# A change to a kernel

A Trainium2 kernel in Tile. Each change is traced through the code before it is run; then its result is given, and at the end why.

## The kernel

This version passes the check below. Parts that the changes do not touch are left out, as marked.

~~~python
from contextlib import ExitStack
import concourse.bass as bass
import concourse.tile as tile
from concourse import mybir
from concourse._compat import with_exitstack
from concourse.masks import make_identity
F32 = mybir.dt.float32
BF16 = mybir.dt.bfloat16
AF = mybir.ActivationFunctionType
ALU = mybir.AluOpType
AX = mybir.AxisListType
PSUM = bass.MemoryType.PSUM
P = 128
D = 128
S = 256
NH = 16
HD = 8
NG = 4
NJ = 4
FF = 512
NE = 8
EPS = 1e-5
SCALE = HD ** -0.5
NEG = -1e30
LAG = 13
V_BUFS = 4
QK_BUFS = 4
AHEAD = 7
COLS = ["ln1_g", "ln1_b", "lnx_g", "lnx_b", "ln2_g", "ln2_b", "bq", "bk", "bqx", "bkx", "bv", "bvx"]
C_FC = len(COLS)
C_B1 = C_FC + FF // P
NCOL = C_B1 + 2 * (NE + 1)
R_BO, R_BOX, R_BM, R_SC = 0, D, 2 * D, 3 * D
R_GB = R_SC + S
NROW = R_GB + NE
@with_exitstack
def transformer_moe_kernel(ctx: ExitStack, tc: tile.TileContext, ins, out: bass.AP):
    nc = tc.nc
    x_in = ins["x"]
    NT = x_in.shape[0] // P
    NB = NT // 2
    const = ctx.enter_context(tc.tile_pool(name="const", bufs=1))
    h_all = const.tile([P, NT, D], F32, name="h_all")
    xv = x_in.rearrange("(n p) d -> p n d", p=P)
    cols = const.tile([P, NCOL], F32, name="cols")
    nc.scalar.dma_start(out=cols, in_=ins["cols"])
    rows = const.tile([P, NROW], F32, name="rows")
    def weight(name, shape, src, eng):
        t = const.tile(shape, F32, name=name)
        eng.dma_start(out=t, in_=src)
        return t
# ... lines 52 to 58 left out
    def col(i):
        return cols[:, i : i + 1]
    c_of = {n: col(i) for i, n in enumerate(COLS)}
    def row(at, n):
        return rows[:, at : at + n]
    ident = const.tile([P, P], F32, name="ident")
    make_identity(nc, ident)
    ident_b = const.tile([P, P], BF16, name="ident_b")
    make_identity(nc, ident_b)
    nhalf = const.tile([P, 4], F32, name="nhalf")
    nc.gpsimd.memset(nhalf, -0.5)
    strips = const.tile([P, 9 * P + 2 * 32], BF16, name="strips")
# ... lines 71 to 74 left out
    q_spare = {cross: const.tile([HD, S], BF16, name=f"q_spare{int(cross)}") for cross in (False, True)}
    k_spare = const.tile([HD, 3, S], BF16, name="k_spare")
    parts = const.tile([1, 3, S], BF16, name="parts")
    mod32 = const.tile([P, 3 * NJ], F32, name="mod32")
    div32 = const.tile([P, 4], F32, name="div32")
    pick = const.tile([P, NJ, P], BF16, name="pick")
    def spares():
        for cross, t in q_spare.items():
            nc.gpsimd.memset(t, 0.0)
            nc.gpsimd.affine_select(out=t, in_=t, compare_op=ALU.is_ge, fill=NEG, base=2 * cross,
                                    pattern=[[1, S]], channel_multiplier=-32)
        nc.gpsimd.memset(q_spare[True][0:1], 1.0)
        nc.gpsimd.memset(k_spare, 0.0)
        first = k_spare[:, 0, :]
        nc.gpsimd.memset(first, 1.0)
        nc.gpsimd.affine_select(out=first, in_=first, compare_op=ALU.is_ge, fill=0.0, base=0,
                                pattern=[[1, S]], channel_multiplier=-32)
        nc.gpsimd.affine_select(out=first, in_=first, compare_op=ALU.is_ge, fill=0.0, base=31,
                                pattern=[[-1, S]], channel_multiplier=32)
    def diagonals():
        nc.gpsimd.memset(strips[0:32], 0.0)
        for t, n, base in ((eye, 4, 0), (eye_q[True], 5, -2)):
            nc.gpsimd.affine_select(out=t[0:32], in_=t[0:32], compare_op=ALU.not_equal, fill=1.0, base=base,
                                    pattern=[[32, n], [-1, P]], channel_multiplier=1)
        for t, m in ((tri_q, 1), (tri_k, -1)):
            nc.gpsimd.affine_select(out=t[0:32], in_=t[0:32], compare_op=ALU.is_ge, fill=NEG, base=0,
                                    pattern=[[-m, 32]], channel_multiplier=m)
        for g in range(1, NG):
            nc.sync.dma_start(out=strips[32 * g : 32 * g + 32], in_=strips[0:32])
    def logit_parts():
        left = const.tile([1, S], F32, name="left")
        nc.vector.tensor_scalar(left, rows[0:1, R_SC : R_SC + S], -3e38, None, ALU.max)
        for i in range(3):
            nc.vector.tensor_copy(parts[:, i, :], left)
            if i < 2:
                nc.vector.tensor_tensor(left, left, parts[:, i, :], ALU.subtract)
    def picks():
        nc.vector.tensor_reduce(
            mod32, ident.rearrange("p (t r) -> p r t", r=32)[:, 0 : 3 * NJ, :], AX.X, ALU.add)
        nc.vector.tensor_reduce(div32, ident.rearrange("p (t r) -> p t r", r=32), AX.X, ALU.add)
        pick_j = const.tile([P, NJ], F32, name="pick_j")
        nc.vector.tensor_reduce(pick_j, mod32.rearrange("p (t j) -> p j t", j=NJ), AX.X, ALU.add)
        nc.vector.tensor_copy(pick, pick_j.unsqueeze(2).to_broadcast([P, NJ, P]))
    bqs = const.tile([P, 2], F32, name="bqs")
    nc.vector.tensor_scalar(bqs[:, 0:1], c_of["bq"], SCALE, None, ALU.mult)
    nc.vector.tensor_scalar(bqs[:, 1:2], c_of["bqx"], SCALE, None, ALU.mult)
    ps = ctx.enter_context(tc.tile_pool(name="ps", bufs=8, space=PSUM))
    def bank(name):
        return ps.tile([P, 512], F32, tag="ps", name=name)
    out_bias = {cross: const.tile([P, 1, D], F32, name=f"out_bias{int(cross)}") for cross in (False, True)}
    def out_biases():
        for cross, name, w, at in ((False, "bv", wo, R_BO), (True, "bvx", wox, R_BOX)):
            wide = const.tile([P, P], F32, name=f"{name}_wide")
            nc.vector.tensor_copy(wide, c_of[name].to_broadcast([P, P]))
            pb = bank("pb")
            nc.tensor.matmul(pb[:, 0:D], lhsT=wide, rhs=w, start=True, stop=True)
            nc.vector.tensor_tensor(out_bias[cross][:, 0, :], pb[:, 0:D], row(at, D), ALU.add)
    def moments(pool, srcs, tag):
        n = len(srcs)
        st = pool.tile([P, n, 6], F32, tag=f"st{tag}", name="st")
        mv = pool.tile([P, n, 2], F32, tag=f"mv{tag}", name="mv")
        for i, s in enumerate(srcs):
            nc.vector.bn_stats(st[:, i, :], s)
            nc.vector.bn_aggr(mv[:, i, :], st[:, i, :])
        return mv
    def rsqrt(pool, mv, mul, add, tag):
        n = mv.shape[1]
        r = pool.tile([P, n], F32, tag=f"r{tag}", name="r")
        nc.gpsimd.tensor_scalar(r, mv[:, :, 1], mul, add, ALU.mult, ALU.add)
        nc.gpsimd.tensor_tensor(r, r, nhalf[:, 0:n], ALU.pow)
        return r
    def normed(dst, src, mv, r, i):
        nc.vector.tensor_scalar(dst, src, mv[:, i, 0:1], r[:, i : i + 1], ALU.subtract, ALU.mult)
    with ExitStack() as actx:
        wk = actx.enter_context(tc.tile_pool(name="wk", bufs=3))
        wl = actx.enter_context(tc.tile_pool(name="wl", bufs=5))
        wtp = actx.enter_context(tc.tile_pool(name="wtp", bufs=22))
        kx = actx.enter_context(tc.tile_pool(name="kx", bufs=1))
        dram = actx.enter_context(tc.tile_pool(name="dram", bufs=1, space=bass.MemoryType.DRAM))
        def transposed(srcs, g, b, dst):
            pt = bank("pt_x")
            for i, s in enumerate(srcs):
                nc.tensor.transpose(pt[:, i * P : (i + 1) * P], s, ident)
            n = len(srcs) * P
            if g is None:
                nc.scalar.copy(dst, pt[:, 0:n])
            else:
                nc.scalar.activation(dst, pt[:, 0:n], AF.Identity, bias=b, scale=g)
        def query_rows(name):
            return dram.tile([NJ, 32, 4, S], BF16, name=name)
        def key_rows(name):
            return dram.tile([NJ, 32, 4, 3, S], BF16, name=name)
        q_rows = {cross: [query_rows(f"q{int(cross)}{i}") for i in range(QK_BUFS)] for cross in (False, True)}
        k_rows = [key_rows(f"k{i}") for i in range(QK_BUFS)]
        kx_rows = key_rows("kx")
        def fill_spare(d, src):
            n = len(src.shape) - 1
            if n == 1:
                to = d.rearrange("c (g d) i t -> d (c g) i t", d=HD)[:, :, 3, :]
                nc.sync.dma_start(out=to, in_=src.unsqueeze(1).to_broadcast([HD, NJ * NG, S]))
            else:
                to = d.rearrange("c (g d) i j t -> d (c g) i (j t)", d=HD)[:, :, 3, :]
                nc.sync.dma_start(out=to, in_=src.rearrange("d j t -> d (j t)").unsqueeze(1).to_broadcast([HD, NJ * NG, 3 * S]))
        def projected(*todo):
            n = len(todo)
            pq = bank("pq")
            for i, (w, xT, _, _, _) in enumerate(todo):
                nc.tensor.matmul(pq[:, i * S : i * S + S], lhsT=w, rhs=xT, start=True, stop=True)
            x = wk.tile([P, n, S], F32, tag="qk", name="qk", bufs=2)
            for i, (_, _, bias, scale, _) in enumerate(todo):
                nc.scalar.activation(x[:, i, :], pq[:, i * S : i * S + S], AF.Identity, bias=bias, scale=scale)
            p = wk.tile([P, n, 3, S], BF16, tag="qkp", name="qkp", bufs=2)
            nc.gpsimd.tensor_copy(p[:, :, 0, :], x)
            nc.gpsimd.tensor_tensor(x, x, p[:, :, 0, :], ALU.subtract)
            nc.gpsimd.tensor_copy(p[:, :, 1, :], x)
            nc.gpsimd.tensor_tensor(p[:, :, 2, :], x, p[:, :, 1, :], ALU.subtract)
# ... lines 191 to 197 left out
        def load_queries(t, d):
            nc.sync.dma_start(out=t, in_=d.rearrange("c m i t -> (m i) c t"))
        def load_keys(t, d):
            nc.sync.dma_start(out=t.rearrange("p c j t -> p c (j t)"), in_=d.rearrange("c m i j t -> (m i) c (j t)"))
        qs = {cross: [kx.tile([P, NJ, S], BF16, name=f"qs{int(cross)}{i}") for i in range(QK_BUFS)]
              for cross in (False, True)}
        krs = [kx.tile([P, NJ, 3, S], BF16, name=f"kr{i}") for i in range(QK_BUFS)]
        krx = kx.tile([P, NJ, 3, S], BF16, name="krx")
        WINDOW = (0, 32, 82, 114)
        VW = 164
        def of_heads(t, n):
            return t.rearrange("p s (j x) -> p s j x", x=41)[:, :, :, 0:n]
        def values(w, xT, dst):
            pv = bank("pv")
            for t in range(2):
                nc.tensor.matmul(pv[:, t * D : (t + 1) * D], lhsT=xT[:, t * P : (t + 1) * P], rhs=w,
                                 start=True, stop=True)
            for t in range(2):
                nc.scalar.copy(of_heads(dst[:, t], HD),
                               pv[:, t * D : (t + 1) * D].rearrange("p (s j d) -> p s j d", j=NJ, d=HD))
        v_pads = [kx.tile([P, 2, NG, VW], F32, name=f"vpad{i}") for i in range(V_BUFS)]
        v_cross = kx.tile([P, 2, NG, VW], F32, name="vpadx")
        def value_frame(t):
            nc.vector.memset(t, 0.0)
            for kb in range(2):
                nc.vector.memset(of_heads(t[:, kb], HD + 1)[:, :, :, HD : HD + 1], 1.0)
        mps = {}
        for cross in (False, True):
            for qb in range(2):
                for i in range(2):
                    mps[cross, qb, i] = kx.tile([P, NG, 32], BF16, name=f"mparts{int(cross)}{qb}{i}")
        def max_frames(cross):
            for qb in range(2):
                for i in range(2):
                    nc.gpsimd.memset(mps[cross, qb, i], 0.0)
        encT = kx.tile([P, S], F32, name="encT")
        def encoder_rows():
            fill_spare(kx_rows, k_spare)
            to = kx_rows.rearrange("c (g d) i j t -> d (c g) i (j t)", d=HD)[0:1, :, 3, :]
            nc.sync.dma_start(out=to, in_=parts.rearrange("d j t -> d (j t)").unsqueeze(1).to_broadcast([1, NJ * NG, 3 * S]))
        def encoder_turned():
            transposed([enc[:, 0, :], enc[:, 1, :]], None, None, encT)
        def encoder_keys():
            projected((wkvx[:, 0:D], encT, c_of["bkx"], 1.0, kx_rows))
            load_keys(krx, kx_rows)
        def encoder_values():
            value_frame(v_cross)
            values(wkvx[:, D : 2 * D], encT, v_cross)
        held = {}
        def take(key, x):
            assert key not in held, key
            held[key] = x
        def give(key, x):
            assert held.pop(key) is x
        class Attention:
            def __init__(self, b, cross):
                self.b, self.cross = b, cross
                self.hs = [h_all[:, 2 * b + t, :] for t in range(2)]
                self.ms, self.mp, self.wts, self.avs, self.done = {}, {}, {}, {}, 0
            def load(self):
                self.x = wl.tile([P, 2, D], F32, tag="x", name="x")
                nc.sync.dma_start(out=self.x, in_=xv[:, 2 * self.b : 2 * self.b + 2, :])
            def spares(self):
                i = self.b % QK_BUFS
                fill_spare(q_rows[self.cross][i], q_spare[self.cross])
                if not self.cross:
                    fill_spare(k_rows[i], k_spare)
            def normed_in(self):
                self.xn = wk.tile([P, 2, D], F32, tag="xn", name="xn")
                if self.cross:
                    mv = moments(wk, self.hs, "a")
                    r = rsqrt(wk, mv, 1.0, EPS, "a")
                    for t in range(2):
                        normed(self.xn[:, t, :], self.hs[t], mv, r, t)
                else:
                    xs = [self.x[:, t, :] for t in range(2)]
                    mv = moments(wk, xs, "a")
                    r1 = rsqrt(wk, mv, 1.0, EPS, "a")
                    r2 = rsqrt(wk, mv, 1.0 + EPS, EPS * EPS, "b")
                    for t in range(2):
                        normed(self.xn[:, t, :], xs[t], mv, r2, t)
                        normed(self.hs[t], xs[t], mv, r1, t)
            def biased(self):
                h = h_all[:, 2 * self.b : 2 * self.b + 2, :]
                nc.gpsimd.tensor_tensor(h, h, out_bias[self.cross].to_broadcast([P, 2, D]), ALU.add)
            def turned(self):
                self.xT = wk.tile([P, S], F32, tag="xT", name="xT")
                n = "lnx" if self.cross else "ln1"
                transposed([self.xn[:, 0, :], self.xn[:, 1, :]], c_of[n + "_g"], c_of[n + "_b"], self.xT)
            def projections(self):
                i = self.b % QK_BUFS
                take(("qs", self.cross, i), self)
                self.qs = qs[self.cross][i]
                dq = q_rows[self.cross][i]
                if self.cross:
                    projected((wqx, self.xT, bqs[:, 1:2], SCALE, dq))
                    load_queries(self.qs, dq)
                    self.kr, self.vp = krx, v_cross
                    return
                take(("kr", i), self)
                self.kr = krs[i]
# ... lines 299 to 301 left out
                load_keys(self.kr, k_rows[i])
            def values(self):
                take(("v", self.b % V_BUFS), self)
                self.vp = v_pads[self.b % V_BUFS]
                if self.b < V_BUFS:
                    value_frame(self.vp)
                values(wqkv[:, 2 * D : 3 * D], self.xT, self.vp)
            def query_halves(self):
                out = []
                for qb in range(2):
                    n = 4 if qb == 0 and not self.cross else 2
                    out += [(qb, range(j, j + n), gp) for j in range(0, NJ, n) for gp in range(2)]
                return out
            def maxima(self, qb, js, gp):
                nk = S if qb else (P + 2 if self.cross else P)
                n = len(js)
                if qb not in self.ms:
                    self.ms[qb] = wl.tile([P, NG, NJ], F32, tag="m", name="m")
                m = self.ms[qb]
                work, tiles = {}, []
                for g in (2 * gp, 2 * gp + 1):
                    st = slice(32 * g, 32 * g + 32)
                    t3 = bank("sc")[:, 0 : n * nk].rearrange("p (c k) -> p c k", k=nk)
                    tiles.append((g, t3))
                    todo = [(nk, t3[:, c, :], self.qs[st, j, qb * P : qb * P + P], self.kr[st, j, part, 0:nk],
                             (c, part) == (0, 0)) for c, j in enumerate(js) for part in range(3)]
                    for a in range(5 if self.cross and not qb else 4):
                        k0 = qb * P + 32 * a
                        w = min(32, nk - k0)
                        todo.append((n * w, t3[:, :, k0 : k0 + w], eye_q[self.cross][st, a, :],
                                     tri_q[st, 0:w].unsqueeze(1).to_broadcast([32, n, w]), False))
                    work[g] = todo
                def after():
                    for g, t3 in tiles:
                        nc.vector.tensor_reduce(m[:, g, js[0] : js[0] + n], t3, AX.X, ALU.max, negate=True)
                return work, after
            def split(self, qb):
                m = self.ms[qb]
                mp = self.mp[qb] = mps[self.cross, qb, self.b % 2]
                r = wk.tile([P, NG, NJ], F32, tag="mr", name="mr")
                for i in range(3):
                    p = mp[:, :, NJ * i : NJ * i + NJ]
                    nc.gpsimd.tensor_copy(p, m if i == 0 else r)
                    if i < 2:
                        nc.gpsimd.tensor_tensor(r, m if i == 0 else r, p, ALU.subtract)
            def turned_maxima(self, qb):
                if qb == 0:
                    self.mT = wl.tile([P, S], BF16, tag="mT", name="mT")
                pt = ps.tile([P, P], BF16, tag="ps", name="pt_m")
                nc.tensor.transpose(pt, self.mp[qb].rearrange("p g r -> p (g r)"), ident_b)
                nc.scalar.copy(self.mT[:, qb * P : qb * P + P], pt)
            def key_halves(self):
                out = []
                for kb in range(2):
                    n = 4 if kb and not self.cross else 2
                    out += [(kb, range(j, j + n), gp) for j in range(0, NJ, n) for gp in range(2)]
                return out
            def queries(self, kb):
                q0 = 0 if kb == 0 else (P - 2 if self.cross else P)
                return q0, S - q0
            def weights(self, kb, js, gp):
                q0, nq = self.queries(kb)
                n = len(js)
                work, tiles = {}, []
                for g in (2 * gp, 2 * gp + 1):
                    st = slice(32 * g, 32 * g + 32)
                    t = bank("st")[:, 0 : n * nq]
                    t3 = t.rearrange("p (c q) -> p c q", q=nq)
                    tiles.append((g, t))
                    todo = []
                    for c, j in enumerate(js):
                        for part in range(3):
                            todo.append((nq, t3[:, c, :], self.kr[st, j, part, kb * P : kb * P + P],
                                         self.qs[st, j, q0:S], (c, part) == (0, 0)))
                        todo.append((nq, t3[:, c, :], pick[st, j, :], self.mT[st, q0:S], False))
                    for a in range(4):
                        at = 32 * a - (2 if self.cross and kb == 0 else 0)
                        skip = max(0, -at)
                        w = 32 - skip
                        todo.append((n * w, t3[:, :, at + skip : at + 32], eye[st, a, :],
                                     tri_k[st, skip:32].unsqueeze(1).to_broadcast([32, n, w]), False))
                    work[g] = todo
                def after():
                    for g, t in tiles:
                        w = wtp.tile([P, 512], F32, tag="wt", name="wt")
                        nc.scalar.activation(w[:, 0 : n * nq], t, AF.Exp)
                        for c, j in enumerate(js):
                            self.wts[kb, g, j] = w[:, c * nq : (c + 1) * nq]
                    self.done += 1
                    if self.done == len(self.key_halves()):
                        give(("qs", self.cross, self.b % QK_BUFS), self)
                        if not self.cross:
                            give(("kr", self.b % QK_BUFS), self)
                return work, after
            def weighted(self, qb):
                av = bank("av")[:, 0:S].rearrange("p (h q) -> p h q", h=2)
                todo = []
                for kb in range(2):
                    at, _ = self.queries(kb)
                    q0 = max(at, qb * P)
                    n = (qb + 1) * P - q0
                    if n > 0:
                        todo += [(kb, j, g, q0 - qb * P, q0 - at, n) for j in range(NJ) for g in range(NG)]
                for i, (kb, j, g, to, q, n) in enumerate(todo):
                    nc.tensor.matmul(
                        av[32 * g : 32 * g + 32, j // 2, to : to + n],
                        lhsT=self.vp[:, kb, g, WINDOW[j] : WINDOW[j] + 32], rhs=self.wts[kb, g, j][:, q : q + n],
                        start=i < NG, stop=i >= len(todo) - NG, skip_group_check=True)
                avs = self.avs[qb] = wk.tile([P, 2, P], F32, tag="avs", name="avs", bufs=6)
                nc.scalar.copy(avs, av)
                if qb:
                    self.wts = {}
                    if not self.cross:
                        give(("v", self.b % V_BUFS), self)
            def back(self):
                pa = bank("pa").rearrange("p (t h r) -> p t h r", t=2, h=2)
                for t in range(2):
                    for h in range(2):
                        nc.tensor.transpose(pa[:, t, h, :], self.avs[t][:, h, :], ident)
                rec = wk.tile([P, 2, 2, NG, 2], F32, tag="rec", name="rec")
                self.a = wk.tile([P, 2, NG, NJ, HD], F32, tag="a", name="a")
                for t in range(2):
# ... lines 424 to 426 left out
                    nc.vector.tensor_tensor(self.a[:, t].rearrange("p s (h j) d -> p h s j d", h=2), of[:, :, :, :, 0:HD],
                                            rec[:, t].unsqueeze(4).to_broadcast([P, 2, NG, 2, HD]), ALU.mult)
            def turned_back(self):
                pt = bank("pt_a")
                for t in range(2):
                    nc.tensor.transpose(pt[:, t * P : t * P + P],
                                        self.a[:, t].rearrange("p s j d -> p (s j d)"), ident)
                self.aT = wk.tile([P, S], F32, tag="aT", name="aT")
                nc.scalar.copy(self.aT, pt[:, 0:S])
            def joined(self):
                po = bank("po")
                for t in range(2):
                    nc.tensor.matmul(po[:, t * D : t * D + D], lhsT=self.aT[:, t * P : t * P + P],
                                     rhs=wox if self.cross else wo, start=True, stop=True)
                nc.vector.tensor_tensor(h_all[:, 2 * self.b : 2 * self.b + 2, :],
                                        po[:, 0 : 2 * D].rearrange("p (t d) -> p t d", t=2),
                                        h_all[:, 2 * self.b : 2 * self.b + 2, :], ALU.add)
        def issue(*works):
            todo = {}
            for w in works:
                for g, t in w.items():
                    todo.setdefault(g, []).extend(t)
            done = dict.fromkeys(todo, 0)
            while todo:
                g = min(todo, key=lambda g: done[g])
                cost, dst, lhsT, rhs, start = todo[g].pop(0)
                done[g] += cost + 8
                nc.tensor.matmul(dst, lhsT=lhsT, rhs=rhs, start=start, stop=False, skip_group_check=True)
                if not todo[g]:
                    del todo[g]
        pairs = [(Attention(b, False), Attention(b, True)) for b in range(NB)]
        extra, filled = {}, {}
        def on(step, f, *args):
            extra.setdefault(step, []).append((f, args))
        def full(step, cost, f, *args):
            e = step + step % 2
            if filled.get(e, 0) + cost > 1.9 and filled.get(e + 2, 0) < filled.get(e, 0):
                e += 2
            filled[e] = filled.get(e, 0) + cost
            on(e, f, *args)
            return e
        by_query, by_key, first, free = {}, {}, {}, {}
        at = begun = ended = 0
        cross = True
        while ended < NB:
            ready = ended < begun and first[ended] <= at
            cross = begun == NB or (ready and not cross) or begun - ended == AHEAD
            if cross:
                x = pairs[ended][1]
                at = max(at, first[ended])
                ended += 1
            else:
                x = pairs[begun][0]
                begun += 1
            at = max(at, *(free.get((x.cross, what, x.b % n), at) for what, n in (("qk", QK_BUFS), ("v", V_BUFS))))
            at += at % 2
            halves, keys = x.query_halves(), x.key_halves()
            s = at
            at += len(halves)
            if not x.cross:
                on(s - 22, x.load)
            on(s - 18, x.normed_in)
            if x.b < QK_BUFS:
                on(s - 17, x.spares)
            on(s + 2, x.biased)
            e = full(s - 14, 0.35, x.turned)
            e = full(e + 2, 0.5 if x.cross else 0.9, x.projections)
            assert e <= s - 8, (e, s)
            if not x.cross:
                full(e + 2, 0.55, x.values)
            for i, h in enumerate(halves):
                by_query[s + i] = (x, h)
            for qb in range(2):
                last = s + max(i for i, h in enumerate(halves) if h[0] == qb)
                on(last + 1, x.split, qb)
                e = full(last + 3, 0.13, x.turned_maxima, qb)
                assert e < s + LAG
            for i, h in enumerate(keys):
                by_key[s + LAG + i] = (x, h)
            end = s + LAG + len(keys)
            free[x.cross, "qk", x.b % QK_BUFS] = end + 14
            half = end if x.cross else s + LAG + sum(h[0] == 0 for h in keys)
            e = full(half + 1, 1.2 if x.cross else 0.9, x.weighted, 0)
            e = full(max(e, end + 1), 1.8, x.weighted, 1)
            free[x.cross, "v", x.b % V_BUFS] = e + 12
            e = full(e + 2, 0.5, x.back)
            e = full(e + 2, 0.25, x.turned_back)
            e = full(e + 2, 0.6, x.joined)
            first[x.b] = e + 20
        on(-18, spares)
        on(-15, diagonals)
        on(-13, max_frames, False)
        on(-11, picks)
        on(-9, out_biases)
        full(-5, 0.5, encoder_turned)
        on(-5, logit_parts)
        on(-4, encoder_rows)
        full(-2, 0.5, encoder_keys)
        full(0, 0.5, encoder_values)
        on(2, max_frames, True)
        with tc.manual_schedule(engines={mybir.EngineType.PE}):
            s = min(extra) // 2 * 2 - 1
            while s <= max(extra):
                works = []
                for t in (s, s + 1):
                    works += [x.maxima(*h) for x, h in [by_query[t]]] if t in by_query else []
                    works += [x.weights(*h) for x, h in [by_key[t]]] if t in by_key else []
                issue(*[w for w, _ in works])
                for _, after in works:
                    after()
                for f, args in sorted(extra.get(s, []) + extra.get(s + 1, []),
                                      key=lambda e: e[0].__name__ == "weighted"):
                    f(*args)
                s += 2
    late = ctx.enter_context(tc.tile_pool(name="late", bufs=1))
    x_all = late.tile([P, NT, D], F32, name="x_all")
    wfc = late.tile([P, FF], F32, name="wfc")
    nc.sync.dma_start(out=wfc, in_=ins["fc_w"])
    wmlp = late.tile([P, FF // P, D], F32, name="wmlp")
    nc.sync.dma_start(out=wmlp, in_=ins["mlp_proj_w"].rearrange("(c p) d -> p c d", p=P))
    wgate = late.tile([P, NE], F32, name="wgate")
    nc.sync.dma_start(out=wgate, in_=ins["gate_w"])
    for i in range(0, NT, 8):
        nc.sync.dma_start(out=x_all[:, i : i + 8, :], in_=xv[:, i : i + 8, :])
    w1 = late.tile([P, NE + 1, 2 * D], F32, name="w1")
    w2 = late.tile([P, NE + 1, D], F32, name="w2")
# ... lines 553 to 557 left out
    lg = late.tile([P, NT, NE], F32, name="lg")
    CH = 4
    NCH = NT // CH
    cwp = late.tile([P, NT, 32], BF16, name="cwp")
    nc.gpsimd.memset(cwp, 0.0)
    nc.gpsimd.memset(cwp[:, :, 3 * NE : 3 * NE + 1], 1.0)
    rank = late.tile([P, NE], F32, name="rank")
    for e in range(NE):
        nc.gpsimd.memset(rank[:, e : e + 1], float(NE - e))
    sel_e = late.tile([P, NE], F32, name="sel_e")
    nc.vector.tensor_reduce(
        sel_e, ident.rearrange("p (t r) -> p r t", r=32)[:, 0:NE, :], AX.X, ALU.add)
    for i in range(1, 3):
        more = late.tile([P, NE], F32, name=f"sel_{i}")
        nc.vector.tensor_reduce(
            more, ident.rearrange("p (t r) -> p r t", r=32)[:, NE * i : NE * i + NE, :], AX.X, ALU.add)
        nc.vector.tensor_tensor(sel_e, sel_e, more, ALU.add)
    sel = late.tile([P, NE, P], BF16, name="sel")
    nc.vector.tensor_copy(sel, sel_e.unsqueeze(2).to_broadcast([P, NE, P]))
    bias2 = late.tile([P, D], F32, name="bias2")
# ... lines 578 to 583 left out
    bias3 = late.tile([P, 3, D], BF16, name="bias3")
    def in_parts(eng, dst, src):
        for i in range(3):
            eng.tensor_copy(dst[i], src)
            if i < 2:
                eng.tensor_tensor(src, src, dst[i], ALU.subtract)
    in_parts(nc.gpsimd, [bias3[:, i, :] for i in range(3)], bias2)
    GC = 4
    def choose(pool, k):
        n = GC * CH
        t0 = k * n
        def big_t(name):
            return pool.tile([P, n, NE], F32, tag=name, name=name)
        def small_t(name):
            return pool.tile([P, n], F32, tag=name, name=name)
        def bc(a):
            return a.unsqueeze(2).to_broadcast([P, n, NE])
        rank_b = rank.unsqueeze(1).to_broadcast([P, n, NE])
        def first_of(src, mx, name):
            at = big_t(f"at{name}")
            nc.vector.tensor_tensor(at, src, bc(mx), ALU.is_equal)
            nc.vector.tensor_tensor(at, at, rank_b, ALU.mult)
            top = small_t(f"top{name}")
            nc.vector.tensor_reduce(top, at, AX.X, ALU.max)
            one = big_t(f"one{name}")
            nc.vector.tensor_tensor(one, at, bc(top), ALU.is_equal)
            return one
# ... lines 611 to 634 left out
    ch_ = ctx.enter_context(tc.tile_pool(name="choose", bufs=1))
    with ExitStack() as mctx:
        wk = mctx.enter_context(tc.tile_pool(name="wkm", bufs=3))
        gp_ = mctx.enter_context(tc.tile_pool(name="gelu", bufs=3))
        def shift(mv, r, tag):
            s = wk.tile([P, CH], F32, tag=f"s{tag}", name="s")
            nc.gpsimd.tensor_tensor(s, mv[:, :, 0], r, ALU.mult)
            nc.gpsimd.tensor_scalar(s, s, -1.0, None, ALU.mult)
            return s
        def tiles_of(t):
            return [t[:, i, :] for i in range(CH)]
        class Chunk:
            def __init__(self, c):
                self.c = c
                self.sl = slice(c * CH, c * CH + CH)
                self.hs = h_all[:, self.sl, :]
                self.xs = x_all[:, self.sl, :]
            def wide(self, name, bufs):
                return wk.tile([P, CH, D], F32, tag=name, name=name, bufs=bufs)
            def stats_in(self):
                mv = moments(wk, tiles_of(self.hs), "a")
                self.r = rsqrt(wk, mv, 1.0, EPS, "a")
                self.s = shift(mv, self.r, "a")
                self.xn = self.wide("xn", 2)
            def norm_in(self, i):
                nc.scalar.activation(self.xn[:, i, :], self.hs[:, i, :], AF.Identity,
                                     bias=self.s[:, i : i + 1], scale=self.r[:, i : i + 1])
            def residual(self):
                self.h3 = self.wide("h3", 6)
                nc.gpsimd.tensor_tensor(self.h3, self.hs, row(R_BM, D).unsqueeze(1).to_broadcast([P, CH, D]), ALU.add)
            def turned(self):
                pt = bank("pt")
                for i in range(CH):
                    nc.tensor.transpose(pt[:, i * P : (i + 1) * P], self.xn[:, i, :], ident)
                self.xT = wk.tile([P, CH * P], F32, tag="xT", name="xT")
                nc.scalar.activation(self.xT, pt, AF.Identity, bias=c_of["ln2_b"], scale=c_of["ln2_g"])
            def up(self, f):
                if f == 0:
                    self.g = gp_.tile([P, FF // P, CH * P], F32, tag="g", name="g")
                pf = bank("pf")
                nc.tensor.matmul(pf, lhsT=wfc[:, f * P : (f + 1) * P], rhs=self.xT, start=True, stop=True)
                nc.scalar.activation(self.g[:, f, :], pf, AF.Gelu_apprx_tanh, bias=col(C_FC + f))
            def down(self):
                po = bank("po").rearrange("p (i d) -> p i d", d=D)
                for i in range(CH):
                    for f in range(FF // P):
                        nc.tensor.matmul(po[:, i, :], lhsT=self.g[:, f, i * P : (i + 1) * P], rhs=wmlp[:, f, :],
                                         start=f == 0, stop=f == FF // P - 1)
                nc.vector.tensor_tensor(self.h3, po, self.h3, ALU.add)
                mv = moments(wk, tiles_of(self.h3), "b")
                self.r = rsqrt(wk, mv, 1.0, EPS, "b")
                self.s = shift(mv, self.r, "b")
            def norm_out(self, i):
                nc.scalar.activation(self.h3[:, i, :], self.h3[:, i, :], AF.Identity,
                                     bias=self.s[:, i : i + 1], scale=self.r[:, i : i + 1])
            def add(self):
                nc.gpsimd.tensor_tensor(self.xs, self.xs, self.h3, ALU.add)
            def stats_again(self):
                self.mv = moments(wk, tiles_of(self.xs), "c")
                self.r = rsqrt(wk, self.mv, 1.0, EPS, "c")
            def norm_again(self):
                self.xm = self.wide("xm", 2)
                for i in range(CH):
                    normed(self.xm[:, i, :], self.xs[:, i, :], self.mv, self.r, i)
            def turned_again(self):
                pt = bank("pt")
                for i in range(CH):
                    nc.tensor.transpose(pt[:, i * P : (i + 1) * P], self.xm[:, i, :], ident)
                nc.scalar.copy(xnT[:, self.c * CH * P : (self.c + 1) * CH * P], pt)
            def gate(self):
                pg = bank("pg")[:, 0 : CH * NE].rearrange("p (i e) -> p i e", e=NE)
                for i in range(CH):
                    t = self.c * CH + i
                    nc.tensor.matmul(pg[:, i, :], lhsT=xnT[:, t * P : (t + 1) * P], rhs=wgate, start=True, stop=True)
                nc.vector.tensor_tensor(
                    lg[:, self.sl, :], pg, row(R_GB, NE).unsqueeze(1).to_broadcast([P, CH, NE]), ALU.add)
        pieces = [(7, "norm_again"), (0, "stats_in")]
        for f in range(FF // P):
            pieces += [(3, "up", f), (1, "norm_in", f)]
        pieces += [(1, "residual"), (2, "turned"), (6, "stats_again"), (7, "turned_again")]
        pieces += [(5, "norm_out", i) for i in range(CH)]
        pieces += [(5, "add"), (4, "down"), (8, "gate")]
        chunks = [Chunk(c) for c in range(NCH)]
        chosen = [choose(ch_, k) for k in range(NCH // GC)]
        E = mybir.EngineType
        with tc.manual_schedule(engines={E.PE, E.Activation, E.DVE, E.Pool}):
            for s in range(NCH + 8):
                for at, piece, *args in pieces:
                    if 0 <= s - at < NCH:
                        getattr(chunks[s - at], piece)(*args)
                if s >= GC + 8:
                    next(chosen[0], None)
    hp = ctx.enter_context(tc.tile_pool(name="hp", bufs=2))
    wk = ctx.enter_context(tc.tile_pool(name="wke", bufs=3))
    ov = out.rearrange("(n p) d -> p n d", p=P)
    def experts(c):
        rhs = xnT[:, c * CH * P : (c + 1) * CH * P]
        pw = ps.tile([P, P], BF16, tag="ps", name="pw")
        nc.tensor.transpose(pw, cwp[:, c * CH : (c + 1) * CH, :].rearrange("p t r -> p (t r)"), ident_b)
        cwd = wk.tile([P, CH, P], BF16, tag="cwd", name="cwd")
        nc.vector.tensor_tensor(
            cwd, pw.unsqueeze(1).to_broadcast([P, CH, P]),
            div32.unsqueeze(2).to_broadcast([P, CH, P]), ALU.mult)
        h = hp.tile([P, NE + 1, CH * P], F32, tag="h", name="h")
        for e in range(NE + 1):
            pa = bank("pa")
            pb = bank("pb")
            nc.tensor.matmul(pa, lhsT=w1[:, e, 0:D], rhs=rhs, start=True, stop=True)
            nc.tensor.matmul(pb, lhsT=w1[:, e, D : 2 * D], rhs=rhs, start=True, stop=True)
            sa = wk.tile([P, CH * P], F32, tag="sa", name="sa")
            nc.scalar.activation(sa, pa, AF.Silu, bias=col(C_B1 + 2 * e))
            nc.vector.scalar_tensor_tensor(h[:, e, :], pb, col(C_B1 + 2 * e + 1), sa, ALU.add, ALU.mult)
            if e < NE:
                pc = bank("pc")
                nc.tensor.matmul(pc, lhsT=sel[:, e, :], rhs=cwd.rearrange("p t q -> p (t q)"),
                                 start=True, stop=True)
                nc.vector.tensor_tensor(h[:, e, :], h[:, e, :], pc, ALU.mult)
        yield
        po = bank("po").rearrange("p (i d) -> p i d", d=D)
        for i in range(CH):
            for e in range(NE + 1):
                nc.tensor.matmul(po[:, i, :], lhsT=h[:, e, i * P : (i + 1) * P], rhs=w2[:, e, :],
                                 start=e == 0, stop=False)
            for j in range(3):
                nc.tensor.matmul(po[:, i, :], lhsT=cwd[:, i, :], rhs=bias3[:, j, :], start=False, stop=j == 2)
        mv = moments(wk, [po[:, i, :] for i in range(CH)], "d")
        r = rsqrt(wk, mv, 1.0, EPS, "d")
        y = wk.tile([P, CH, D], F32, tag="y", name="y")
        for i in range(CH):
            normed(y[:, i, :], po[:, i, :], mv, r, i)
        nc.gpsimd.tensor_tensor(y, y, x_all[:, c * CH : (c + 1) * CH, :], ALU.add)
        nc.sync.dma_start(out=ov[:, c * CH : (c + 1) * CH, :], in_=y)
    for _ in chosen[0]:
# ... lines 768 to 777 left out
def kernel(**inputs):
# ... lines 779 to 783 left out
    def halves(b):
        return [b[..., i : i + P].reshape(-1, P) for i in range(0, b.shape[-1], P)]
# ... lines 786 to 811 left out
    for name, v in given.items():
        v = np.ascontiguousarray(v)
        arrays[f"in_{name}_dram"] = v
        ins[name] = nc.dram_tensor(f"in_{name}_dram", v.shape, mybir.dt.from_np(v.dtype), kind="ExternalInput").ap()
    o = nc.dram_tensor("out_dram", given["x"].shape, F32, kind="ExternalOutput").ap()
# ... lines 817 to 821 left out
~~~

## The check

Each version is built for the chip and then run in the instruction-level simulator with its race detector on. The run must end, and the outputs must be finite and agree with the reference within bounds. A version can fail by a data race, a semaphore race, a deadlock, NaN or inf, wrong values, a read of memory that it has not written, or a refusal by the build. The simulator fills memory that was never written with NaN and refuses most reads of bytes that still belong to an earlier tile. Tile gives a tile its slot at its first write; tiles of one tag take their slots in the order in which the code first writes them, while other ready work may be reordered; a deadlock over slots is found when the kernel is built. The race detector takes semaphore waits and drains, with what follows from them, as order. Queue order serves between TensorE's matmuls and transposes, except in the row-tile case below; on another engine it does not order a compute instruction's write after an earlier compute instruction's read, whatever the distance. It also counts as data races, when nothing orders them, two engines on one PSUM bank and 32-partition quadrant, reads included; two matmuls from different row tiles of one tiling mode into one bank and quadrant; and two Pool instructions in which different Q7 cores both read or both write the same 16 partitions, the cores being counted from each operand's start partition. A wait on an engine's compute instruction covers its earlier compute instructions. Most reads of SBUF or PSUM bytes last written under another tensor's name are refused, padding included.

## Change 1, to the kernel above

~~~diff
--- before.py
+++ after.py
@@ -118,9 +118,9 @@
     bqs = const.tile([P, 2], F32, name="bqs")
     nc.vector.tensor_scalar(bqs[:, 0:1], c_of["bq"], SCALE, None, ALU.mult)
     nc.vector.tensor_scalar(bqs[:, 1:2], c_of["bqx"], SCALE, None, ALU.mult)
-    ps = ctx.enter_context(tc.tile_pool(name="ps", bufs=8, space=PSUM))
-    def bank(name):
-        return ps.tile([P, 512], F32, tag="ps", name=name)
+    rings = {}
+    def bank(name, dtype=F32, n=512):
+        return rings["ps"].tile([P, n], dtype, tag="ps", name=name)
     out_bias = {cross: const.tile([P, 1, D], F32, name=f"out_bias{int(cross)}") for cross in (False, True)}
     def out_biases():
         for cross, name, w, at in ((False, "bv", wo, R_BO), (True, "bvx", wox, R_BOX)):
@@ -146,9 +146,11 @@
     def normed(dst, src, mv, r, i):
         nc.vector.tensor_scalar(dst, src, mv[:, i, 0:1], r[:, i : i + 1], ALU.subtract, ALU.mult)
     with ExitStack() as actx:
+        rings["sc"] = actx.enter_context(tc.tile_pool(name="ps_sc", bufs=2, space=PSUM))
+        rings["ps"] = actx.enter_context(tc.tile_pool(name="ps_a", bufs=4, space=PSUM))
         wk = actx.enter_context(tc.tile_pool(name="wk", bufs=3))
         wl = actx.enter_context(tc.tile_pool(name="wl", bufs=5))
-        wtp = actx.enter_context(tc.tile_pool(name="wtp", bufs=22))
+        wtp = actx.enter_context(tc.tile_pool(name="wtp", bufs=1))
         kx = actx.enter_context(tc.tile_pool(name="kx", bufs=1))
         dram = actx.enter_context(tc.tile_pool(name="dram", bufs=1, space=bass.MemoryType.DRAM))
         def transposed(srcs, g, b, dst):
@@ -276,7 +278,8 @@
                     r2 = rsqrt(wk, mv, 1.0 + EPS, EPS * EPS, "b")
                     for t in range(2):
                         normed(self.xn[:, t, :], xs[t], mv, r2, t)
-                        normed(self.hs[t], xs[t], mv, r1, t)
+                        nc.gpsimd.tensor_scalar(self.hs[t], xs[t], mv[:, t, 0:1], r1[:, t : t + 1],
+                                                ALU.subtract, ALU.mult)
             def biased(self):
                 h = h_all[:, 2 * self.b : 2 * self.b + 2, :]
                 nc.gpsimd.tensor_tensor(h, h, out_bias[self.cross].to_broadcast([P, 2, D]), ALU.add)
@@ -318,11 +321,12 @@
                 if qb not in self.ms:
                     self.ms[qb] = wl.tile([P, NG, NJ], F32, tag="m", name="m")
                 m = self.ms[qb]
-                work, tiles = {}, []
+                work = {}
+                t4 = rings["sc"].tile([P, 2, 512], F32, tag="sc", name="sc")[:, :, 0 : n * nk].rearrange(
+                    "p g (c k) -> p g c k", k=nk)
                 for g in (2 * gp, 2 * gp + 1):
                     st = slice(32 * g, 32 * g + 32)
-                    t3 = bank("sc")[:, 0 : n * nk].rearrange("p (c k) -> p c k", k=nk)
-                    tiles.append((g, t3))
+                    t3 = t4[:, g % 2]
                     todo = [(nk, t3[:, c, :], self.qs[st, j, qb * P : qb * P + P], self.kr[st, j, part, 0:nk],
                              (c, part) == (0, 0)) for c, j in enumerate(js) for part in range(3)]
                     for a in range(5 if self.cross and not qb else 4):
@@ -332,8 +336,7 @@
                                      tri_q[st, 0:w].unsqueeze(1).to_broadcast([32, n, w]), False))
                     work[g] = todo
                 def after():
-                    for g, t3 in tiles:
-                        nc.vector.tensor_reduce(m[:, g, js[0] : js[0] + n], t3, AX.X, ALU.max, negate=True)
+                    nc.vector.tensor_reduce(m[:, 2 * gp : 2 * gp + 2, js[0] : js[0] + n], t4, AX.X, ALU.max, negate=True)
                 return work, after
             def split(self, qb):
                 m = self.ms[qb]
@@ -347,7 +350,7 @@
             def turned_maxima(self, qb):
                 if qb == 0:
                     self.mT = wl.tile([P, S], BF16, tag="mT", name="mT")
-                pt = ps.tile([P, P], BF16, tag="ps", name="pt_m")
+                pt = bank("pt_m", BF16, P)
                 nc.tensor.transpose(pt, self.mp[qb].rearrange("p g r -> p (g r)"), ident_b)
                 nc.scalar.copy(self.mT[:, qb * P : qb * P + P], pt)
             def key_halves(self):
@@ -383,7 +386,8 @@
                     work[g] = todo
                 def after():
                     for g, t in tiles:
-                        w = wtp.tile([P, 512], F32, tag="wt", name="wt")
+                        cols, bufs = (512, 20) if n * nq > 260 else (260, 10)
+                        w = wtp.tile([P, cols], F32, tag=f"wt{cols}", name="wt", bufs=bufs)
                         nc.scalar.activation(w[:, 0 : n * nq], t, AF.Exp)
                         for c, j in enumerate(js):
                             self.wts[kb, g, j] = w[:, c * nq : (c + 1) * nq]
@@ -458,11 +462,14 @@
         extra, filled = {}, {}
         def on(step, f, *args):
             extra.setdefault(step, []).append((f, args))
-        def full(step, cost, f, *args):
-            e = step + step % 2
-            if filled.get(e, 0) + cost > 1.9 and filled.get(e + 2, 0) < filled.get(e, 0):
-                e += 2
-            filled[e] = filled.get(e, 0) + cost
+        def full(step, cost, f, *args, reach=4):
+            columns = f.__name__ == "weighted"
+            def price(e):
+                busy = filled.get(e, [])
+                mixed = any(c != columns for c, _ in busy)
+                return max(0, sum(t for _, t in busy) + cost - 1.6) + 0.3 * mixed + 0.1 * (e - step)
+            e = min(range(step + step % 2, step + reach + 1, 2), key=price)
+            filled.setdefault(e, []).append((columns, cost))
             on(e, f, *args)
             return e
         by_query, by_key, first, free = {}, {}, {}, {}
@@ -484,13 +491,13 @@
             s = at
             at += len(halves)
             if not x.cross:
-                on(s - 22, x.load)
-            on(s - 18, x.normed_in)
+                on(s - 24, x.load)
+            on(s - 20, x.normed_in)
             if x.b < QK_BUFS:
-                on(s - 17, x.spares)
+                on(s - 19, x.spares)
             on(s + 2, x.biased)
-            e = full(s - 14, 0.35, x.turned)
-            e = full(e + 2, 0.5 if x.cross else 0.9, x.projections)
+            e = full(s - 16, 0.5, x.turned)
+            e = full(e + 2, 0.6 if x.cross else 1.1, x.projections, reach=min(4, s - 8 - e - 2))
             assert e <= s - 8, (e, s)
             if not x.cross:
                 full(e + 2, 0.55, x.values)
@@ -499,31 +506,35 @@
             for qb in range(2):
                 last = s + max(i for i, h in enumerate(halves) if h[0] == qb)
                 on(last + 1, x.split, qb)
-                e = full(last + 3, 0.13, x.turned_maxima, qb)
+                e = full(last + 3, 0.13, x.turned_maxima, qb, reach=s + LAG - last - 4)
                 assert e < s + LAG
             for i, h in enumerate(keys):
                 by_key[s + LAG + i] = (x, h)
             end = s + LAG + len(keys)
             free[x.cross, "qk", x.b % QK_BUFS] = end + 14
             half = end if x.cross else s + LAG + sum(h[0] == 0 for h in keys)
-            e = full(half + 1, 1.2 if x.cross else 0.9, x.weighted, 0)
-            e = full(max(e, end + 1), 1.8, x.weighted, 1)
+            e = full(half + 1, 1.2 if x.cross else 0.9, x.weighted, 0, reach=2)
+            e = full(max(e, end + 1), 1.8, x.weighted, 1, reach=2)
             free[x.cross, "v", x.b % V_BUFS] = e + 12
             e = full(e + 2, 0.5, x.back)
             e = full(e + 2, 0.25, x.turned_back)
             e = full(e + 2, 0.6, x.joined)
-            first[x.b] = e + 20
-        on(-18, spares)
-        on(-15, diagonals)
-        on(-13, max_frames, False)
-        on(-11, picks)
-        on(-9, out_biases)
-        full(-5, 0.5, encoder_turned)
+            first[x.b] = e + 22
+        on(-20, spares)
+        on(-17, diagonals)
+        on(-15, max_frames, False)
+        on(-13, picks)
+        on(-11, out_biases)
+        full(-5, 0.5, encoder_turned, reach=2)
         on(-5, logit_parts)
         on(-4, encoder_rows)
-        full(-2, 0.5, encoder_keys)
-        full(0, 0.5, encoder_values)
+        full(-2, 0.4, encoder_keys, reach=2)
+        full(0, 0.4, encoder_values)
         on(2, max_frames, True)
+        import collections
+        print(collections.Counter(''.join(sorted({'C' if c else 'w' for c,_ in v})) for v in filled.values()), 'steps', max(by_key), 'at', at)
+        print([round(sum(t for _,t in filled.get(e,[])),1) for e in range(min(filled),max(filled),2)])
+        print(sum(1 for e in range(200) if e not in by_query), sum(1 for e in range(60,400) if e not in by_query), sum(1 for e in range(60,400) if e not in by_key))
         with tc.manual_schedule(engines={mybir.EngineType.PE}):
             s = min(extra) // 2 * 2 - 1
             while s <= max(extra):
@@ -538,6 +549,7 @@
                                       key=lambda e: e[0].__name__ == "weighted"):
                     f(*args)
                 s += 2
+    rings["ps"] = ctx.enter_context(tc.tile_pool(name="ps", bufs=8, space=PSUM))
     late = ctx.enter_context(tc.tile_pool(name="late", bufs=1))
     x_all = late.tile([P, NT, D], F32, name="x_all")
     wfc = late.tile([P, FF], F32, name="wfc")
@@ -729,7 +741,7 @@
     ov = out.rearrange("(n p) d -> p n d", p=P)
     def experts(c):
         rhs = xnT[:, c * CH * P : (c + 1) * CH * P]
-        pw = ps.tile([P, P], BF16, tag="ps", name="pw")
+        pw = bank("pw", BF16, P)
         nc.tensor.transpose(pw, cwp[:, c * CH : (c + 1) * CH, :].rearrange("p t r -> p (t r)"), ident_b)
         cwd = wk.tile([P, CH, P], BF16, tag="cwd", name="cwd")
         nc.vector.tensor_tensor(
~~~

### Trace

1. The diff in order.
 - `bank` now draws from `rings["ps"]`.
 - In the attention phase, `ps_sc` has 2 slots of `[P, 2, 512]` F32 and `ps_a` has 4 slots. Afterwards `ps` has 8 slots.
 - `wtp` is split into tags `wt512` (20 slots) and `wt260` (10 slots), replacing 22 slots of 512 columns.
 - The `hs` normalisation moves from DVE to Pool.
 - `maxima` uses one two-bank tile and one reduce.
 - `pt_m` and `pw` come from `bank`.
 - `full` chooses a step by price, with `reach`.
 - Load, norm, spares and turned move 2 steps earlier, `first` is `e + 22`, and the setup steps shift.
 - Three prints are added.

2. PSUM space. A `sc` tile is 2 * 512 * 4 = 4096 bytes, or 2 banks, so two slots take 4 banks. `ps_a` takes the other 4, giving 8 of 8. Both pools close with `actx` before the 8-slot pool opens. `out_biases` at -11 runs after `rings["ps"]` is set. PSUM fits.

3. Row tiles and banks. `t3 = t4[:, g % 2]` puts g = 0 and 1 (or 2 and 3) in separate banks, and every matmul output is at most 256 columns in one bank. The next tile in a slot waits for the reduce, which waits for all matmuls of both banks. No two row tiles share a bank unordered.

4. The merged reduce. The input is `[P, 2, n, nk]` (nk = 256, 128 or 130). The output `m[:, 2*gp : 2*gp+2, js]` is `[P, 2, n]`. There is one PSUM input, and the Trainium skill's advanced details page allows one instruction to read several PSUM banks. Values match the two old reduces.

5. Pool `tensor_scalar`. `xs`, `mv`, `r1` and `hs` are all in SBUF, all start at partition 0, and each core keeps its own 16 partitions. Tile adds waits between Pool and DVE. The arithmetic is the same subtract and multiply.

6. Do the `wt` slots deadlock?
 - Self makes 8 tiles for kb=0 and 4 for kb=1, all 512 wide, so 12. Cross makes 8 of 512 and 8 of 260.
 - Self ends at s+19, and `weighted(1)` lands at s+20 or s+22. In pair (s+21, s+22) the next attention has 8, so 12 + 8 = 20 of 20.
 - Cross `weighted(1)` lands by s+26. A following self has all 12 by then: 8 + 12 = 20.
 - Width 260 with cross after cross (the tail): 8 + 4 = 12 at s+26, above 10. Two exps wait, but the other two free their `st` banks, so `av` gets a bank and its matmuls release the old weights. The wait resolves.

7. The `take`/`give` assertions. Values can now go at s-12 while `free[..., "v", ...] = e + 12`, and weighted is sorted last in a pair. Can values land in the pair of the old `weighted(1)`? By hand:
 - b=0 (s=0): w0 18, w1 20, back 22, turned_back 24, joined 26.
 - b=1 (s=6): w0 24, w1 28, v free at 40.
 - b=2 (s=12): w0 30, w1 32. b=3 (s=18): w0 36, w1 40.
 - b=4 (s=34): turned 18, projections 22, values 26. Slot 0 was given back at 20.
 - b=5 (s=40): the bound is exact. Turned prices 0.35 at 24 and 0.38 at 26, so 24. Projections take 26. Values price 1.05 at 28 and 0.85 at 30, so 30, after the give at 28.
 - b=6 (s=46): turned 34, projections 38, values 42, well after 32.
 
 From there self and cross alternate, so four selfs span about 56 steps and the bound is slack.

8. `qs` reuse. s' is at least end+15 after rounding, so projections are at end+1 or later, one pair after the last weights give the slot back. The assertion holds.

9. `reach` of projections: turned is at most s-12, so s-8-e-2 is at least 2 and the range is not empty. Its result is at most s-8. `turned_maxima` for qb=0 could in principle fall after qb=1, but both read the same prices apart from qb=0's own 0.13, with 0.1 per step added, so that needs a narrow tie. None appears in the trips run.

10. Setup order: `spares` at -20 precedes `x.spares` at -19 by a pair, and `logit_parts` at -5 comes before `encoder_rows` at -4 within its pair. Cross `normed_in` at s-20 is at least e+2 after `joined`. These close.

11. SBUF in bytes per partition, attention phase.
 - `kx`: qs 8 * 2048 = 16384; krs and krx 5 * 6144 = 30720; value frames 5 * 5248 = 26240; mparts 2048; encT 1024. Sum 76416.
 - `wl`: 5 * (1024 + 512 + 64) = 8000.
 - `wk`: qk 4096, qkp 6144, xn 3072, xT 3072, avs 6144, a 3072, aT 3072, small ones about 1056. Sum about 29700.
 - `wtp`: before 22 * 2048 = 45056; after 20 * 2048 + 10 * 1040 = 51360, padded about 51500. Growth is about 6400.
 - `const` without `h_all`: weights and enc about 5100 (partly left out), rows 2592, strips 2432, spares and parts 4096, identities 768, pick 1024, out_bias 1024, left 1024, wides 1024, small ones about 350. Sum about 19400.
 - Total without `h_all`: about 185000 after the change, about 178600 before.

12. `h_all` takes NT * 512 bytes, and NT is not printed. The Trainium skill's SBUF page leaves about 208 KiB = 212992 bytes. With NT = 64, `h_all` is 32768: before, about 211400 fits with under one 2048-byte slot spare; after, about 217800 is nearly 5 KiB over. With NT = 32 the sum is about 201400 and fits. The new prints count idle steps over `range(60, 400)`. At 14 steps per pair, a steady stretch to 400 needs about 28 or more pairs, which points to NB = 32 and NT = 64. The odd count of 22, and a narrower tag in place of more full slots, also fit a full memory. Nothing else in the phase shrinks, so no line pays for the growth.

13. Weighing. The slot counts, assertions, banks and operands close. The one open fault is space: 6.4 KB is added to a phase that appears to have less than 2 KB spare. It would be met at the build, before any run. It depends on NT, which is inferred from the step range, so the forecast is a build refusal with real doubt. If NT is smaller, the riskiest new access is the values write for b=5, closed by its price placing it at step 30 after the give at 28.

Verdict before the run: the build refuses it (chance of passing: 40 in 100).

### Result

The version was refused by the build.

~~~text
ValueError: Not enough space for pool "kx" with 74.625 kb per partition, max_allocated=0 in MemoryType.SB. There was 69.6875 kb per partition left
  Pool allocated at kernel.py:154
  line 830, in kernel: transformer_moe_kernel(tc, ins, o)
~~~

## Trying a fix

Steps 11 and 12 found this fault. The refused `kx` asks 74.625 kb, exactly step 11's 76416 bytes, against 69.6875 kb left: 5056 bytes short after the growth of `wtp`. Trimming `wt260` would tighten the count in step 6, so the `wk` rings pay instead.

~~~diff
--- before.py
+++ after.py
@@ -266,5 +266,5 @@
                     fill_spare(k_rows[i], k_spare)
             def normed_in(self):
-                self.xn = wk.tile([P, 2, D], F32, tag="xn", name="xn")
+                self.xn = wk.tile([P, 2, D], F32, tag="xn", name="xn", bufs=2)
                 if self.cross:
                     mv = moments(wk, self.hs, "a")
@@ -412,5 +412,5 @@
                         lhsT=self.vp[:, kb, g, WINDOW[j] : WINDOW[j] + 32], rhs=self.wts[kb, g, j][:, q : q + n],
                         start=i < NG, stop=i >= len(todo) - NG, skip_group_check=True)
-                avs = self.avs[qb] = wk.tile([P, 2, P], F32, tag="avs", name="avs", bufs=6)
+                avs = self.avs[qb] = wk.tile([P, 2, P], F32, tag="avs", name="avs", bufs=4)
                 nc.scalar.copy(avs, av)
                 if qb:
@@ -424,5 +424,5 @@
                         nc.tensor.transpose(pa[:, t, h, :], self.avs[t][:, h, :], ident)
                 rec = wk.tile([P, 2, 2, NG, 2], F32, tag="rec", name="rec")
-                self.a = wk.tile([P, 2, NG, NJ, HD], F32, tag="a", name="a")
+                self.a = wk.tile([P, 2, NG, NJ, HD], F32, tag="a", name="a", bufs=2)
                 for t in range(2):
                     of = pa[:, t].rearrange("p h (s r) -> p h s r", r=32)[:, :, :, 0:18].rearrange(
@@ -436,5 +436,5 @@
                     nc.tensor.transpose(pt[:, t * P : t * P + P],
                                         self.a[:, t].rearrange("p s j d -> p (s j d)"), ident)
-                self.aT = wk.tile([P, S], F32, tag="aT", name="aT")
+                self.aT = wk.tile([P, S], F32, tag="aT", name="aT", bufs=2)
                 nc.scalar.copy(self.aT, pt[:, 0:S])
             def joined(self):
~~~

The four rings give back 2048 + 3 * 1024 = 5120 bytes, 64 more than the shortfall, and all `wt` slots stay. Four `avs` slots hold two attentions, and `xn`, `a` and `aT` are read a few steps after they are written, so a wait should resolve. The refusal came before the step planner ran, so an assertion, a missing `mT` or a deadlock over the four `ps_a` banks could still show. Passing is likelier than not. Chance of passing: 70 in 100.

The patched version passed the check.

The pass confirms that 5120 bytes were enough and that all 30 `wt` slots can stay; it was run in the simulator, not on a chip. The patch cures the shortage. It gives up one slot each of `xn`, `a` and `aT`, and two of `avs`, so less work can overlap there. No ring's cut was tested alone. The remark that the refusal came before the step planner ran was wrong. The space left already counts the `wt` tiles, which are made only in `weights`' `after`, and that runs after the plan is complete. The message also names no line inside `transformer_moe_kernel` as the place of the error, so the body had been traced by then. An assertion or a missing `mT` would have shown first, and of the build only later stages, such as the slot waits, were still untested. Fewer `wt` slots with an adjusted schedule would be another place to mend.

## Why change 1 failed

The build's message reports that `kx` needs more than was left; pools open at the same time share one partition budget. Before the change `wtp` took 22 * 2048 = 45056 bytes. With an equally large `kx`, that left about 1.2 KiB spare, or about 1.4 KiB if each 1040-byte slot is padded to 1056. The new `cols, bufs` line grows `wtp` by 6304 bytes before padding. `wtp` is opened before `kx`, so `kx` is the pool refused.

On a chip. The build refuses this version, so no program exists and nothing reaches a chip.

The trace in hindsight. Steps 11 and 12 decided it. The predicted overrun, 217800 less about 212,800, or about 5,000 bytes, is near the true 5056.

Step 12 rested on a guess: NT is not printed, and 64 was inferred from the range of the prints. The shortage fits that value closely, and the doubt over space is settled. Step 11's share for weights and `enc` was partly on left-out lines.

The refusal itself does not test the slot waits of step 6. The assertions of steps 7 to 9 run while the code is traced, and the refusal came after that. The pass of the patched version tests both: its `wt` slots and its step plan are those of the change, so no assertion fails and no deadlock over slots arises with them.

To carry over. When one tag is split into two with separate `bufs`, multiply out both against the old pool, and add up the other pools open at the same time, since a later pool such as `kx` can be the one that no longer fits.
